# A change to a kernel

A Trainium2 kernel in raw Bass. Each change is traced through the code before it is run; then its result is given, and at the end why.

## The inputs

From the reference program:

~~~python
kernel_name = 'mk_rec_standalone_d1_rec_r8_c4a14f'
~~~

The reference program's inputs, by name, type and shape:

~~~text
r_edge_index: int32 [2, 125000]
r_cate_features: int32 [5, 125000]
L0_rec_cont_features: float32 [8, 125000]
L0_rec_node_emb: float32 [62500, 64]
L0_rec_cate_table: float32 [1250, 64]
L0_rec_Wc: float32 [320, 64]
L0_rec_bc: float32 [64]
L0_rec_ln1_g: float32 [64]
L0_rec_ln1_b: float32 [64]
L0_rec_bn_g: float32 [8]
L0_rec_bn_b: float32 [8]
L0_rec_Wq: float32 [8, 64]
L0_rec_bq: float32 [64]
L0_rec_ln2_g: float32 [64]
L0_rec_ln2_b: float32 [64]
L0_rec_Wm: float32 [128, 64]
L0_rec_bm: float32 [64]
L0_rec_ln3_g: float32 [64]
L0_rec_ln3_b: float32 [64]
L0_rec_Wf: float32 [192, 1]
L0_rec_bf: float32 [1]
~~~

## The kernel

This version passes the check below. Parts that the changes do not touch are left out, as marked.

~~~python
import concourse.bass as bass
from concourse import mybir
from contextlib import ExitStack
import numpy as np
N = 62500
D = 64
E = 125000
OFF = 1250
CATE = 5
CONT = 8
LAYERS = 3
EPS = 1e-5
P = 125
COLS = E // P
HI = N // P
HALF = COLS // 2
TOP = 8
ROUND = 2 * TOP
ROUNDS_MAX = -(-HALF // TOP)
RS = 12
LISTW = (ROUNDS_MAX + 1) * ROUND
FILL_SRC = -float(2 ** 25)
FILL_DST = -float(2 ** 25) + 65534.0
SB = 1000
TILES = SB // P
NSB = E // SB
BLK = 500
NB = SB // BLK
KT = OFF // P
NKT = CATE * KT
RING = 10
GR = 4
TB = BLK // P
PRIME = 1
GSTEP = 10
XROWS = 6 * CONT
XPARTS = ((0, 0), (0, 1), (0, 2), (1, 0), (1, 1), (2, 0))
F_MAX = 13
def rec_kernel(nc, src_e, dst_e, cate, cont, node_emb, tableT, Wc, bc, ln1_g, ln1_b, bn_g, bn_b,
               Wq6, partmask, bq, ln2_g, ln2_b, Wm, bm, ln3_g, ln3_b, Wf, bf, y):
    f32, bf16, f16, i32 = mybir.dt.float32, mybir.dt.bfloat16, mybir.dt.float16, mybir.dt.int32
    ALU, ACT, AX = mybir.AluOpType, mybir.ActivationFunctionType, mybir.AxisListType
    RMAX = bass.bass_isa.ReduceOp.max
    ds = bass.ds
    ctx = ExitStack()
    with ctx:
        def sb(name, shape, dt=f32):
            return ctx.enter_context(nc.sbuf_tensor(name, shape, dt))
        def sem(name):
            return ctx.enter_context(nc.semaphore(name))
        cate16_d = nc.dram_tensor("cate16_d", [NSB, CATE * SB], f16, kind="Internal").ap()
        cxp_d = [nc.dram_tensor(f"cxp{k}_d", [NSB, CONT * SB], bf16, kind="Internal").ap() for k in range(3)]
        u_d = [nc.dram_tensor(f"u{l}_d", [N, 4], f32, kind="Internal").ap() for l in range(LAYERS)]
        out_d = nc.dram_tensor("out_d", [N, 2], f32, kind="Internal").ap()
        yd_d = nc.dram_tensor("yd_d", [E, 1], f32, kind="Internal").ap()
        def views(area):
            at = [0]
            def take(shape, dt=f32):
                words = int(np.prod(shape[1:])) * (2 if dt in (f16, bf16) else 4) // 4
                v = area[0:shape[0], at[0]:at[0] + words]
                at[0] += words
                assert at[0] <= area.shape[1], (at[0], area.shape)
                if dt != f32:
                    v = v.bitcast(dt)
                if len(shape) > 2:
                    names = "abcd"[:len(shape) - 1]
                    v = v.rearrange(f"p ({' '.join(names)}) -> p {' '.join(names)}", **dict(zip(names, shape[1:])))
                return v
            return take
        wide = sb("wide", [128, 15500])
        take = views(wide)
        cont_f = take([P, CONT, SB])
        cate_i = take([P, CATE * SB], i32)
        cate_h = take([P, CATE * SB], f16)
        take = views(wide)
        take([P, CONT * SB])
        cont_part = take([P, CONT, SB], bf16)
        take = views(wide)
        tabT = take([D, OFF])
        Tf = take([P, KT, CATE, D])
        take = views(wide)
        onehot = [take([P, SB], f16) for _ in range(RING)]
        cate_b = [take([P, CATE, SB], f16) for _ in range(2)]
        lo_part = [take([D, BLK]) for _ in range(NB)]
        SD = [take([128, BLK]) for _ in range(NB)]
        R = [take([128, BLK]) for _ in range(NB)]
        cx = [take([XROWS, SB], bf16) for _ in range(2)]
        listmem = sb("listmem", [P, 5 * LISTW])
        take = views(listmem)
        col_key = take([P, 2, HALF])
        valid = take([P, COLS], i32)
        dst_f = take([P, COLS])
        packed = views(listmem)([P, 5, LISTW], i32)
        CH = 20
        NCH = HI // CH
        nodemem = sb("nodemem", [P, 2 * CH * D])
        take = views(nodemem)
        nchunk = [take([P, CH, D]) for _ in range(2)]
# ... lines 99 to 142 left out
        bstat = sb("bstat", [P, 4, CONT])
        sqj = sb("sqj", [P, SB])
        bnp = sb("bnp", [P, 2, CONT])
        onesm = sb("onesm", [P, P])
        pidx_i = sb("pidx_i", [P, 1], i32)
        pidx = sb("pidx", [P, 1])
        wc = sb("wc", [D, CATE, D])
        wsum = sb("wsum", [128, 8])
        T16 = sb("T16", [P, KT, CATE, 2 * D], f16)
        bcb = sb("bcb", [P, D])
        tmax = sb("tmax", [128, 2])
        sc_i = sb("sc_i", [128, 2], i32)
# ... lines 155 to 159 left out
        bqr = sb("bqr", [1, D])
        one1 = sb("one1", [1, 1])
        bqc = sb("bqc", [128, 1])
# ... lines 163 to 173 left out
        X = [[sb(f"X{q}{b}", [128, BLK]) for b in range(NB)] for q in range(2)]
        SQ = [sb(f"SQ{b}", [128, BLK]) for b in range(NB)]
        ZB = [sb(f"ZB{b}", [P, TB, D + 1]) for b in range(NB)]
        ZQ = [sb(f"ZQ{b}", [P, TB, D]) for b in range(NB)]
        var3 = sb("var3", [P, COLS])
        num3 = sb("num3", [P, COLS])
        bank = [ctx.enter_context(nc.psum_tensor(f"bank{k}", [128, 512], f32)) for k in range(8)]
        psA = [[bank[2 * q + b] for b in range(NB)] for q in range(2)]
        acc = [bank[4], bank[5]]
        psCV, psZ = bank[6], bank[7]
        psT, psX, psO, psS = [bank[0], bank[1]], [bank[2], bank[3]], [bank[4], bank[5]], bank[6]
        s_ends, s_cate, s_cont, s_par, s_tabT = sem("ends_loaded"), sem("cate_loaded"), sem("cont_loaded"), sem("params_loaded"), sem("tabT_loaded")
        s_w4 = sem("w4_loaded")
        s_nch = [sem(f"nodes_loaded{k}") for k in range(2)]
        s_iota, s_dve, s_id = sem("iotas_ready"), sem("dve_chain"), sem("ident_ready")
        s_xt, s_xs, s_xo = sem("nodes_transposed"), sem("nodesT_copied"), sem("nodes_projected")
        s_cmax, s_call, s_nr = sem("counts_ready"), sem("counts_reduced"), sem("rounds_ready")
        s_cateh, s_cxp, s_store = sem("cate16_ready"), sem("features_part_ready"), sem("scratch_stored")
        s_bs, s_bt, s_bsq, s_sqs, s_bv = sem("bn_sums"), sem("bn_totals"), sem("bn_centred"), sem("bn_squares"), sem("bn_sqrt")
        s_wc, s_tps, s_tev = sem("wc_ready"), sem("T_product"), sem("T_copied")
        s_tmax, s_tall, s_bqp, s_bqd = sem("tmax_ready"), sem("tmax_reduced"), sem("bq_ready"), sem("bq_column")
# ... lines 195 to 210 left out
        s_sslot, s_sg, s_sout = sem("src_slots_ready"), [sem("s_gathered0"), sem("s_gathered1")], sem("ys_copied")
        s_own = {e: sem(f"carries_waits_{e}") for e in ("dve", "pool", "sp", "pe")}
        t_cate = [sem(f"t_cate_loaded{q}") for q in range(2)]
        t_cx = [sem(f"t_cx_loaded{q}") for q in range(2)]
# ... lines 215 to 224 left out
        BACK = TOP + PRIME
        block = ctx.enter_context(nc.Block())
        def rows(v, n, parts):
            return v.rearrange("(o c) -> o c", o=1).broadcast_to([parts, n])
        NPAR = 17
        PASS_SB = RS + 2
        TAIL = 1 + len(passes) * PASS_SB
        def schedule(eng, body, between):
            body(0, 0, 0, prev=False)
            for n in range(len(passes)):
                i0 = 1 + n * PASS_SB
                with eng.Fori(0, RS // 2) as it:
                    body(2 * it + i0, 1, it + i0 // 2, graph=(n, 2 * it))
                    body(2 * it + (i0 + 1), 0, it + (i0 + 1) // 2, graph=(n, 2 * it + 1))
                between(n)
                body(i0 + RS, 1, (i0 + RS) // 2, nodes=n)
                body(i0 + RS + 1, 0, (i0 + RS + 1) // 2)
            with eng.Fori(0, (NSB - TAIL - 2) // 2) as it:
                body(2 * it + TAIL, 1, it + TAIL // 2)
                body(2 * it + (TAIL + 1), 0, it + (TAIL + 1) // 2)
            body(NSB - 2, 1, (NSB - 2) // 2)
            body(NSB - 1, 0, (NSB - 1) // 2, last=True)
        @block.sync
        def _(sp):
            sp.dma_start(cate_i, cate).then_inc(s_cate, 16)
            sp.dma_start(cont_f, cont.rearrange("s (c k) -> s c k", c=CONT)).then_inc(s_cont, 16)
            def par(dst, src):
                sp.dma_start(dst, src).then_inc(s_par, 16)
            par(wc[:, :, :], Wc.rearrange("d (c k) -> d c k", c=CATE))
            par(bcb[:, :], rows(bc, D, P))
            par(bnp[:, 0, :], rows(bn_g, CONT, P))
            par(bnp[:, 1, :], rows(bn_b, CONT, P))
            par(wq6[:, :], Wq6)
            par(pmask[:, :], partmask)
            par(bqr[:, :], rows(bq, D, 1))
            for k, (g, b) in enumerate(((ln1_g, ln1_b), (ln2_g, ln2_b))):
                par(g12[D * k:D * k + D, :], g.rearrange("(c o) -> c o", o=1))
                par(b12[D * k:D * k + D, :], b.rearrange("(c o) -> c o", o=1))
            par(wm[:, 0:D], Wm)
            for k, v in enumerate((ln3_g, ln3_b, Wf[2 * D:3 * D], bm)):
                par(v3[:, k, :], rows(v, D, 128))
            par(bfb[:, :], rows(bf, 1, P))
            sp.wait_ge(s_cateh, 1)
            sp.dma_start(cate16_d, cate_h).then_inc(s_store, 16)
            for k in range(3):
                sp.wait_ge(s_cxp, k + 1)
                sp.dma_start(cxp_d[k].rearrange("s (c k) -> s c k", c=CONT), cont_part).then_inc(s_store, 16)
            sp.wait_ge(s_store, 64)
            sp.dma_start(tabT, tableT).then_inc(s_tabT, 16)
            def load(i, q):
                sp.dma_start(cate_b[q],
                             cate16_d[ds(i, 1), :].broadcast_to([P, CATE * SB]).rearrange("p (c k) -> p c k", c=CATE)).then_inc(t_cate[q], 16)
                for g, (a, _) in enumerate(XPARTS):
                    sp.dma_start(cx[q][g * CONT:(g + 1) * CONT, :],
                                 cxp_d[a][ds(i, 1), :].rearrange("o (c k) -> (o c) k", c=CONT)).then_inc(t_cx[q], 16)
            sp.wait_ge(s_prep, 1)
            load(0, 0)
            load(1, 1)
            def body(i, q, u, prev=True, graph=None, nodes=None, last=False):
                if not prev or last:
                    return
                sp.wait_ge(t_oh, i * NKT)
                sp.sem_inc(s_own["sp"], 1)
                sp.wait_ge(t_C, i * NB)
                sp.sem_inc(s_own["sp"], 1)
                load(i + 1, 1 - q)
            schedule(sp, body, lambda n: None)
            sp.wait_ge(s_y, 1)
            sp.dma_start(y, ys[:, :]).then_inc(s_out, 16)
            sp.wait_ge(s_out, 16)
        @block.gpsimd
        def _(pool):
            G = nc.gpsimd
# ... lines 298 to 301 left out
            pool.wait_ge(s_id, 1)
            G.affine_select(out=ident[:, :], in_=ident[:, :], compare_op=ALU.not_equal, fill=1.0, base=0,
                            pattern=[[-1, P]], channel_multiplier=1).then_inc(s_id, 1)
            pool.wait_ge(s_cmax, 1)
            G.partition_all_reduce(call[:, :], cmax[:, :], P, RMAX).then_inc(s_call, 1)
            pool.wait_ge(s_tmax, 1)
            G.partition_all_reduce(tmax[:, 1:2], tmax[:, 0:1], 128, RMAX).then_inc(s_tall, 1)
            pool.wait_ge(s_nr, 1)
            rounds = pool.value_load(nround[0:1, 1:2], min_val=RS, max_val=ROUNDS_MAX)
            def gather(out, table, index, done):
                G.indirect_dma_start(out=out, out_offset=None, in_=table,
                                     in_offset=bass.IndirectOffsetOnAxis(index, 0)).then_inc(done, 16)
            for l in range(LAYERS):
                k = passes[l + 1]
                pool.wait_ge(s_umax, l + 1)
                G.partition_all_reduce(umax[:, 1:2], umax[:, 0:1], P, RMAX).then_inc(s_uall, 1)
                pool.wait_ge(s_utab, l + 1)
                pool.dma_start(u_d[l].rearrange("(p h) k -> p h k", p=P), utab).then_inc(s_ust, 16)
# ... lines 320 to 331 left out
            pool.wait_ge(s_outst, 16)
            pool.dma_start(dlast[:, :], out_d[N - 1:N, 1:2].broadcast_to([P, 1])).then_inc(s_dl, 16)
            G.memset(yd[:, :], 0.0).then_inc(s_ydf, 1)
            pool.wait_ge(s_dl, 16)
# ... lines 336 to 372 left out
            def src_out(c, q):
                pool.wait_ge(s_sg[q], (c - q) * (8 * GSTEP))
                pool.sem_inc(s_own["pool"], 1)
                G.tensor_copy(ys[:, ds((c - 2) * GSTEP, GSTEP)], gs[q][:, :, 0]).then_inc(s_sout, 1)
                pool.wait_ge(s_sout, c - 1)
                pool.sem_inc(s_own["pool"], 1)
            NSTEP = COLS // GSTEP
# ... lines 380 to 386 left out
        @block.tensor
        def _(pe):
            mm = nc.tensor.matmul
            for k in range(2):
                pe.wait_ge(s_bs, k + 1)
                mm(psS[0:P, 8 * k:8 * k + CONT], lhsT=onesm[:, :], rhs=bstat[:, k, :], start=True, stop=True).then_inc(s_bt, 1)
            pe.wait_ge(s_id, 2)
            pe.wait_ge(s_w4, 65)
            groups = [(c, g) for c in range(NCH) for g in range(0, CH // 2, 4)]
            def project(m):
                c, g = groups[m]
                npair = min(4, CH // 2 - g)
                pe.wait_ge(s_xs, m + 1)
                for t in range(npair):
                    hi2 = c * CH + 2 * (g + t)
                    o = psO[hi2 * 2 // 500]
                    last = mm(o[0:P, hi2 * 2 % 500:hi2 * 2 % 500 + 4], lhsT=xT[m % 2][:, t * P:(t + 1) * P], rhs=w4[:, :],
                              start=True, stop=True, skip_group_check=True)
                last.then_inc(s_xo, 1)
            for m, (c, g) in enumerate(groups):
                if g == 0:
                    pe.wait_ge(s_nch[c % 2], 16 * (c // 2 + 1))
                if m >= 2:
                    pe.wait_ge(s_xs, m - 1)
                for t in range(min(4, CH // 2 - g)):
                    last = nc.tensor.transpose(psX[m % 2][0:128, t * P:(t + 1) * P],
                                               nchunk[c % 2][:, 2 * (g + t):2 * (g + t) + 2, :].rearrange("p h d -> p (h d)"), ident[:, :])
                last.then_inc(s_xt, 1)
                if m:
                    project(m - 1)
            project(len(groups) - 1)
            pe.wait_ge(s_bqp, 1)
            mm(psS[D:2 * D, 16:17], lhsT=bqr[:, :], rhs=one1[:, :], start=True, stop=True).then_inc(s_bqd, 1)
            pe.wait_ge(s_wc, 1)
            pe.wait_ge(s_tabT, 16)
            for j in range(KT):
                if j >= 2:
                    pe.wait_ge(s_tev, j - 1)
                mm(psT[j % 2][0:P, 0:CATE * D], lhsT=tabT[:, j * P:(j + 1) * P], rhs=wc[:, :, :].rearrange("d c k -> d (c k)"),
                   start=True, stop=True).then_inc(s_tps, 1)
            pe.wait_ge(s_ready, 1)
            pe.wait_ge(s_nr, 1)
            rounds = pe.value_load(nround[0:1, 0:1], min_val=1, max_val=ROUNDS_MAX)
            pe.wait_ge(s_prep, 1)
            def zero_product(c, start):
                return mm(acc[c][0:P, 0:HI], lhsT=zero_l[:, :], rhs=iota16[:, :], start=start, stop=not start,
                          skip_group_check=True)
            def pass_start(n):
                if n:
                    pe.wait_ge(s_accz, n)
                for c in range(2):
                    zero_product(c, True)
# ... lines 439 to 450 left out
            def feature_product(i, q, u, b, prev):
# ... lines 452 to 458 left out
                mm(psCV[D:2 * D, 0:BLK], lhsT=wqx[:, :], rhs=cx[q][:, b * BLK:(b + 1) * BLK],
                   start=True, stop=True).then_inc(t_C, 1)
            def variances(i, b):
                pe.wait_ge(t_sq, i * NB + (b + 1))
                if b == 0:
                    pe.wait_ge(t_Cfree, i * NB + (NB + PRIME))
                else:
                    pe.wait_ge(t_ln, i * NB + (b + PRIME))
                mm(psCV[:, 0:BLK], lhsT=blockones[:, :], rhs=SQ[b][:, :], start=True, stop=True).then_inc(t_V, 1)
            def last_product(i, b):
                pe.wait_ge(t_R, i * NB + (b + 1 + PRIME))
# ... lines 470 to 473 left out
                last.then_inc(t_Z, 1)
            def body(i, q, u, prev=True, graph=None, nodes=None, last=False):
                if not prev:
                    pass_start(0)
                for kt in range(NKT):
                    c, j = kt // KT, kt % KT
                    pe.wait_ge(t_oh, i * NKT + (kt + 1))
                    for b in range(NB):
                        if kt == 0:
                            pe.wait_ge(t_Afree, i * NB + (b + 1))
                        ins = mm(psA[q][b][:, 0:BLK], lhsT=T16[:, j, c, :], rhs=onehot[kt % RING][:, b * BLK:(b + 1) * BLK],
                                 start=kt == 0, stop=kt == NKT - 1)
                        if kt == NKT - 1 and b == 0:
                            ins.then_inc(t_A, 1)
                    ins.then_inc(t_ohfree, 1)
                    if graph and kt % 3 == 2:
                        graph_tile(graph[0], graph[1], kt // 3)
                    if prev and kt in (6, 12):
                        variances(i - 1, int(kt == 12))
                    if kt in (18, 31):
                        feature_product(i, q, u, int(kt == 31), prev)
                    if prev and kt in (25, 34):
                        last_product(i - 1, int(kt == 34))
            def between(n):
                with pe.If(rounds > RS):
                    with pe.Fori(RS, rounds) as r:
                        for t in range(ROUND):
                            graph_tile(n, r, t)
                for c in range(2):
                    ins = zero_product(c, False)
                ins.then_inc(s_pass, 1)
                if n + 1 < len(passes):
                    pass_start(n + 1)
# ... lines 507 to 512 left out
        def _(act):
            A = nc.scalar.activation
            act.dma_start(ends[:, 0, :], src_e).then_inc(s_ends, 16)
            act.dma_start(ends[:, 1, :], dst_e).then_inc(s_ends, 16)
            act.wait_ge(s_w4, 1)
            for k in range(2):
                for c in range(2):
                    act.dma_start(w4[D * k:D * k + D, 2 * k + c:2 * k + c + 1],
                                  Wf[c * D:(c + 1) * D].rearrange("(d o) -> d o", o=1)).then_inc(s_w4, 16)
            for c in range(2):
                act.dma_start(nchunk[c], node_emb[:, c * CH * D:(c + 1) * CH * D].rearrange("p (c d) -> p c d", d=D)).then_inc(s_nch[c], 16)
            for c in range(CONT):
                act.wait_ge(s_bsq, c + 1)
                if c:
                    act.wait_ge(s_sqs, c)
                A(sqj[:, :], cont_f[:, c, :], ACT.Square, accum_out=bstat[:, 1, c:c + 1]).then_inc(s_sqs, 1)
            act.wait_ge(s_bv, 1)
            A(bstat[:, 3, :], bstat[:, 2, :], ACT.Sqrt).then_inc(s_bv, 1)
            per = -(-(CH // 2) // 4)
            for m in range(NCH * per):
                c, g = m // per, m % per
                w = min(4, CH // 2 - 4 * g) * P
                act.wait_ge(s_xt, m + 1)
                if m >= 2:
                    act.wait_ge(s_xo, m - 1)
                A(xT[m % 2][:, 0:w], psX[m % 2][:, 0:w], ACT.Copy).then_inc(s_xs, 1)
                if g == per - 1 and c + 2 < NCH:
                    act.dma_start(nchunk[c % 2], node_emb[:, (c + 2) * CH * D:(c + 3) * CH * D].rearrange("p (c d) -> p c d", d=D)).then_inc(s_nch[c % 2], 16)
            act.wait_ge(s_nr, 1)
            rounds = act.value_load(nround[0:1, 0:1], min_val=1, max_val=ROUNDS_MAX)
            act.wait_ge(s_prep, 1)
            def feature_evac(i, q, b, prev=True):
                act.wait_ge(t_C, i * NB + (b + 1))
                if prev:
                    act.wait_ge(t_xn, (i - 1) * NB + PRIME)
                A(X[q][b][D:2 * D, :], psCV[D:2 * D, 0:BLK], ACT.Identity, bias=bqc[D:2 * D, :]).then_inc(t_Cfree, 1)
            def lo_copy(i, q, b):
                if b == 0:
                    act.wait_ge(t_A, i + 1)
                else:
                    act.wait_ge(t_ohfree, i * NKT + (NKT + RING))
                act.wait_ge(t_x, i * NB + PRIME)
                A(lo_part[b], psA[q][b][D:2 * D, 0:BLK], ACT.Copy, scale=sc_i[0:D, 0:1].bitcast(f32)).then_inc(t_lo, 1)
            def square(i, q, b):
                act.wait_ge(t_x, i * NB + (b + 1 + PRIME))
                act.wait_ge(t_Cfree, i * NB + (b + 1 + PRIME))
                act.wait_ge(t_V, i * NB + PRIME)
                A(SQ[b][:, :], X[q][b][:, :], ACT.Square).then_inc(t_sq, 1)
            def rstd(i, b):
                act.wait_ge(t_V, i * NB + (b + 1 + PRIME))
                act.wait_ge(t_R, i * NB + PRIME)
                A(SD[b], psCV[:, 0:BLK], ACT.Ln, bias=eps[:, :]).then_inc(t_ln, 1)
                act.wait_ge(t_ln, i * NB + (b + 1 + PRIME))
                A(SD[b], SD[b], ACT.Exp, scale=-0.5).then_inc(t_sd, 1)
            def relu(i, b):
                act.wait_ge(t_xn, i * NB + (b + 1 + PRIME))
                act.wait_ge(t_Z, i * NB + PRIME)
                A(R[b], SD[b], ACT.Relu, scale=g12[:, :], bias=b12[:, :]).then_inc(t_R, 1)
            def last_square(i, b):
                act.wait_ge(t_zb, i * NB + (b + 1 + PRIME))
                act.wait_ge(t_red, i * NB + PRIME)
                A(ZQ[b][:, :, :], ZB[b][:, :, 0:D], ACT.Square).then_inc(t_zq, 1)
            def graph_tile(n, r, t):
                k = passes[n]
# ... lines 577 to 583 left out
                ins.then_inc(s_lo[k], 1)
            def body(i, q, u, prev=True, graph=None, nodes=None, last=False):
                if not prev:
                    feature_evac(i, q, 0, False)
                    feature_evac(i, q, 1, False)
                    return
                order = {0: lambda: lo_copy(i - 1, 1 - q, 0), 1: lambda: lo_copy(i - 1, 1 - q, 1),
                         2: lambda: square(i - 1, 1 - q, 0), 4: lambda: square(i - 1, 1 - q, 1),
                         8: lambda: rstd(i - 1, 0), 14: lambda: rstd(i - 1, 1),
                         19: lambda: feature_evac(i, q, 0), 21: lambda: relu(i - 1, 0), 28: lambda: relu(i - 1, 1),
                         32: lambda: feature_evac(i, q, 1), 40: lambda: last_square(i - 1, 0), 46: lambda: last_square(i - 1, 1)}
                for kt in range(NKT):
                    if kt in order:
                        order[kt]()
                    if graph and graph[0] and kt % 3 == 2 and kt < 3 * ROUND:
                        graph_tile(graph[0], graph[1], kt // 3)
                    if nodes == 0 and kt == 8:
                        act.wait_ge(s_degm, 1)
                        A(degm[:, :], degm[:, :], ACT.Sqrt).then_inc(s_degs, 1)
            def between(n):
                if n:
                    with act.If(rounds > RS):
                        with act.Fori(RS, rounds) as r:
                            for t in range(ROUND):
                                graph_tile(n, r, t)
# ... lines 609 to 619 left out
        def _(dve):
            V = nc.vector
            chain = [0]
            def link(ins):
                chain[0] += 1
                ins.then_inc(s_dve, 1)
                dve.wait_ge(s_dve, chain[0])
            V.memset(w4[:, :], 0.0).then_inc(s_w4, 1)
            V.memset(onesm[:, :], 1.0)
            for x in primed:
                dve.sem_inc(x, PRIME)
            dve.sem_inc(t_ohfree, RING)
            dve.sem_inc(t_Afree, 2 * NB)
            for k in passes:
                dve.sem_inc(s_ohu[k], GR)
                dve.sem_inc(s_hi[k], PRIME)
            for k in passes[1:]:
                dve.sem_inc(s_lo[k], BACK)
            dve.wait_ge(s_cate, 16)
            V.tensor_copy(cate_h, cate_i).then_inc(s_cateh, 1)
            dve.wait_ge(s_cont, 16)
            V.tensor_reduce(bstat[:, 0, :], cont_f, AX.X, ALU.add).then_inc(s_bs, 1)
            dve.wait_ge(s_bt, 1)
            link(V.tensor_scalar(bstat[:, 0, :], psS[0:P, 0:CONT], 1.0 / E, None, ALU.mult))
            for c in range(CONT):
                V.tensor_scalar(cont_f[:, c, :], cont_f[:, c, :], bstat[:, 0, c:c + 1], None, ALU.subtract).then_inc(s_bsq, 1)
            dve.wait_ge(s_iota, 3)
            V.tensor_copy(pidx[:, :], pidx_i[:, :])
# ... lines 648 to 655 left out
            link(V.tensor_reduce(cnt[:, :], valid.rearrange("p (h c) -> p h c", h=2), AX.X, ALU.add))
            V.tensor_reduce(cmax[:, :], cnt[:, :], AX.X, ALU.max).then_inc(s_cmax, 1)
            flat = "p h c -> p (h c)"
            V.memset(keys[:, 0, :, :], FILL_SRC)
# ... lines 660 to 665 left out
            dve.wait_ge(s_call, 1)
            link(V.tensor_scalar(nround[:, 2:3], call[:, :], float(TOP - 1), float(TOP), ALU.add, ALU.max))
            link(V.tensor_scalar(nround[:, 0:1], nround[:, 2:3], 3, None, ALU.arith_shift_right))
            V.tensor_scalar(nround[:, 1:2], nround[:, 0:1], float(RS), None, ALU.max).then_inc(s_nr, 1)
            dve.wait_ge(s_nr, 1)
            rounds = dve.value_load(nround[0:1, 0:1], min_val=1, max_val=ROUNDS_MAX)
            dve.wait_ge(s_sqs, CONT)
            dve.sem_inc(s_bs, 1)
            dve.wait_ge(s_bt, 2)
            V.tensor_scalar(bstat[:, 2, :], psS[0:P, 8:8 + CONT], 1.0 / E, EPS, ALU.mult, ALU.add).then_inc(s_bv, 1)
            dve.wait_ge(s_bv, 2)
            link(V.reciprocal(bstat[:, 3, :], bstat[:, 3, :]))
            dve.wait_ge(s_par, 16 * NPAR)
            link(V.tensor_tensor(bnp[:, 0, :], bnp[:, 0, :], bstat[:, 3, :], ALU.mult))
            for c in range(CONT):
                ins = V.tensor_scalar(cont_f[:, c, :], cont_f[:, c, :], bnp[:, 0, c:c + 1], bnp[:, 1, c:c + 1], ALU.mult, ALU.add)
            link(ins)
            link(V.tensor_copy(cont_part, cont_f))
            dve.sem_inc(s_cxp, 1)
            def centre(w, parts, n):
                m = wsum[0:parts, 0:1]
                link(V.tensor_reduce(m, w, AX.X, ALU.add))
                link(V.tensor_scalar(m, m, 1.0 / n, None, ALU.mult))
                link(V.tensor_scalar(w, w, m, None, ALU.subtract))
            m5 = wsum[0:D, 0:CATE]
            link(V.tensor_reduce(m5, wc[:, :, :], AX.X, ALU.add))
            link(V.tensor_scalar(m5, m5, 1.0 / D, None, ALU.mult))
            link(V.tensor_tensor(wc[:, :, :], wc[:, :, :],
                                 m5.rearrange("p (c o) -> p c o", o=1).broadcast_to([D, CATE, D]), ALU.subtract))
            dve.sem_inc(s_wc, 1)
            V.memset(one1[:, :], 1.0)
            centre(bqr[:, :], 1, D)
            dve.sem_inc(s_bqp, 1)
            link(V.tensor_tensor(cont_f, cont_f, cont_part, ALU.subtract))
            dve.wait_ge(s_store, 32)
            link(V.tensor_copy(cont_part, cont_f))
            dve.sem_inc(s_cxp, 1)
            centre(bcb[:, :], P, D)
            centre(wm[:, 0:D], 128, D)
            centre(wq6[:, :], XROWS, D)
            link(V.tensor_copy(wqp[:, 0, :], wq6[:, :]))
            link(V.tensor_tensor(wq6[:, :], wq6[:, :], wqp[:, 0, :], ALU.subtract))
            link(V.tensor_copy(wqp[:, 1, :], wq6[:, :]))
            link(V.tensor_tensor(wqp[:, 2, :], wq6[:, :], wqp[:, 1, :], ALU.subtract))
            link(V.tensor_scalar(wqr[:, :], wqp[:, 0, :], pmask[:, 0:1], None, ALU.mult))
            link(V.scalar_tensor_tensor(wqr[:, :], wqp[:, 1, :], pmask[:, 1:2], wqr[:, :], ALU.mult, ALU.add))
# ... lines 712 to 716 left out
            link(V.tensor_tensor(cont_f, cont_f, cont_part, ALU.subtract))
            dve.wait_ge(s_store, 48)
            link(V.tensor_copy(cont_part, cont_f))
            dve.sem_inc(s_cxp, 1)
# ... lines 721 to 724 left out
            centre(brow[:, 0:D], P, D)
            link(V.tensor_tensor(wtmp[0:P, :], brow[:, 0:D], gw[0:P, :], ALU.mult))
            link(V.tensor_reduce(brow[:, D:D + 1], wtmp[0:P, :], AX.X, ALU.add))
            link(V.tensor_tensor(wtmp[0:P, :], v3[0:P, 1, :], v3[0:P, 2, :], ALU.mult))
            link(V.tensor_reduce(k0[:, 0:1], wtmp[0:P, :], AX.X, ALU.add))
            link(V.tensor_tensor(k0[:, 1:2], k0[:, 0:1], bfb[:, :], ALU.add))
            dve.wait_ge(s_bqd, 1)
            V.tensor_copy(bqc[D:2 * D, :], psS[D:2 * D, 16:17])
            def power_scale(bits, top):
                link(V.tensor_scalar(bits[:, 0:1], top.bitcast(i32), 0x7F800000, None, ALU.bitwise_and))
                link(V.tensor_scalar(bits[:, 0:1], bits[:, 0:1], -float(F_MAX * 2 ** 23), float(2 ** 23), ALU.add, ALU.max))
                link(V.tensor_scalar(bits[:, 1:2], bits[:, 0:1], -1.0, 254.0 * 2 ** 23, ALU.mult, ALU.add))
            link(V.memset(tmax[:, :], 0.0))
            for j in range(KT):
                dve.wait_ge(s_tps, j + 1)
                V.tensor_copy(Tf[:, j, :, :], psT[j % 2][0:P, 0:CATE * D].rearrange("p (c d) -> p c d", c=CATE)).then_inc(s_tev, 1)
            dve.wait_ge(s_tev, KT)
            link(V.memset(Tf[0:1, 0, :, :], 0.0))
            link(V.tensor_tensor(Tf[:, :, 0, :], Tf[:, :, 0, :],
                                 bcb[:, :].rearrange("p (o d) -> p o d", o=1).broadcast_to([P, KT, D]), ALU.add))
            V.tensor_reduce(tmax[0:P, 0:1], Tf, AX.XYZ, ALU.max, apply_absolute_value=True).then_inc(s_tmax, 1)
            dve.wait_ge(s_xo, NCH * -(-(CH // 2) // 4))
            for c in range(2):
                link(V.tensor_copy(xnode[:, :, c * (HI // 2):(c + 1) * (HI // 2)],
                                   psO[c][0:P, 0:HI].rearrange("p (h a) -> p a h", a=2)))
            dve.wait_ge(s_tall, 1)
            power_scale(sc_i, tmax[:, 1:2])
            Tv = Tf.rearrange("p j c d -> p (j c) d")
            T16v = T16[:, :, :, :].rearrange("p j c d -> p (j c) d")
            link(V.tensor_scalar(Tv, Tv, sc_i[0:P, 1:2].bitcast(f32), None, ALU.mult))
            link(V.tensor_copy(T16v[:, :, 0:D], Tv))
            link(V.tensor_tensor(T16v[:, :, D:2 * D], Tv, T16v[:, :, 0:D], ALU.subtract))
            dve.wait_ge(s_store, 64)
            dve.sem_inc(s_prep, 1)
            PACK_STEPS = 22
            MAGIC = 1.5 * 2 ** 23
            def pack_round(r):
                n = [0]
                def done(ins):
                    n[0] += 1
                    ins.then_inc(s_ext, 1)
                def wait():
                    dve.wait_ge(s_ext, r * PACK_STEPS + (n[0] + PRIME))
                def step(ins):
                    done(ins)
                    wait()
# ... lines 771 to 818 left out
            def node_steps(n):
# ... lines 820 to 822 left out
                def first():
                    dve.wait_ge(s_pass, n + 1)
                    if n == 0:
                        V.tensor_scalar(degm[:, :], acc[0][0:P, 0:HI], 1.0, None, ALU.max).then_inc(s_degm, 1)
                        V.tensor_scalar(dis[:, :], acc[0][0:P, 0:HI], 0.0, None, ALU.is_gt).then_inc(s_accz, 1)
                    else:
# ... lines 829 to 838 left out
                    def inverse():
                        dve.wait_ge(s_degs, 1)
                        link(V.reciprocal(degm[:, :], degm[:, :]))
# ... lines 842 to 846 left out
                if n < LAYERS:
                    add(lambda: link(V.tensor_tensor(un[:, :, :], src[:, :, :], both(dis), ALU.mult)))
                    add(lambda: V.tensor_reduce(umax[:, 0:1], un[:, :, :], AX.XY, ALU.max, apply_absolute_value=True).then_inc(s_umax, 1))
                    for _ in range(8):
                        add(lambda: None)
                    def scale():
                        dve.wait_ge(s_uall, n + 1)
                        power_scale(us_i, umax[:, 1:2])
                        if n:
                            dve.wait_ge(s_ust, 16 * n)
# ... lines 857 to 864 left out
                    def out():
                        dve.wait_ge(s_ust, 16 * LAYERS)
                        V.tensor_copy(otab.rearrange("p h a -> p a h"), outn[:, :, :]).then_inc(s_outt, 1)
                    add(out)
                return steps
            def shift(q, count):
                dve.wait_ge(t_cate[q], count)
                V.tensor_scalar(cate_b[q], cate_b[q], pidx[:, 0:1], None, ALU.subtract).then_inc(t_cm, 1)
            def add_parts(i, q, b):
                dve.wait_ge(t_lo, i * NB + (b + 1))
                V.scalar_tensor_tensor(X[q][b][0:D, :], psA[q][b][0:D, 0:BLK], sc_i[0:D, 0:1].bitcast(f32),
                                       lo_part[b], ALU.mult, ALU.add).then_inc(t_x, 1)
            def free_bank(i, b):
                dve.wait_ge(t_x, i * NB + (b + 1 + PRIME))
                dve.sem_inc(t_Afree, 1)
            def normalise(i, q, b):
                dve.wait_ge(t_sd, i * NB + (b + 1 + PRIME))
                V.tensor_tensor(SD[b], X[q][b][:, :], SD[b], ALU.mult).then_inc(t_xn, 1)
            def last_bias(i, b):
                dve.wait_ge(t_Z, i * NB + (b + 1 + PRIME))
                dve.wait_ge(t_zq, i * NB + PRIME)
                V.tensor_tensor(ZB[b][:, :, :], psZ[0:P, 0:TB * (D + 1)].rearrange("p (t d) -> p t d", t=TB),
                                brow[:, :].rearrange("p (o d) -> p o d", o=1).broadcast_to([P, TB, D + 1]), ALU.add).then_inc(t_zb, 1)
            def last_numerator(i, b):
                dve.wait_ge(t_zb, i * NB + (b + 1 + PRIME))
                V.tensor_copy(num3[:, ds(i * TILES + b * TB, TB)], ZB[b][:, :, D])
            def last_variance(i, b):
                dve.wait_ge(t_zq, i * NB + (b + 1 + PRIME))
                V.tensor_reduce(var3[:, ds(i * TILES + b * TB, TB)], ZQ[b][:, :, :], AX.X, ALU.add).then_inc(t_red, 1)
            def body(i, q, u, prev=True, graph=None, nodes=None, last=False):
                if not prev:
                    shift(0, 16)
                if graph and graph[0] == 0:
                    pack_round(graph[1])
                order = {}
                if prev:
                    j, p = i - 1, 1 - q
                    order = {1: lambda: add_parts(j, p, 0), 2: lambda: free_bank(j, 0), 3: lambda: add_parts(j, p, 1),
                             4: lambda: free_bank(j, 1),
                             18: lambda: normalise(j, p, 0), 23: lambda: normalise(j, p, 1),
                             35: lambda: last_bias(j, 0), 36: lambda: last_numerator(j, 0),
                             43: lambda: last_bias(j, 1), 44: lambda: last_numerator(j, 1),
                             45: lambda: last_variance(j, 0), 49: lambda: last_variance(j, 1)}
                steps = node_steps(nodes) if nodes is not None else []
                dve.wait_ge(t_cm, i + 1)
                for kt in range(NKT):
                    c, jj = kt // KT, kt % KT
                    dve.wait_ge(t_ohfree, i * NKT + (kt + 1))
                    V.tensor_scalar(onehot[kt % RING], cate_b[q][:, c, :], float(P * jj), None, ALU.is_equal).then_inc(t_oh, 1)
                    if kt in order:
                        order[kt]()
                    if graph and kt % 3 == 0 and kt < 3 * ROUND:
                        graph_tile(graph[0], graph[1], kt // 3)
                    if kt >= 5 and kt - 5 < len(steps):
                        steps[kt - 5]()
                    if kt == 40 and not last:
                        shift(1 - q, (u + (2 if q else 1)) * 16)
            def between(n):
                with dve.If(rounds > RS):
                    with dve.Fori(RS, rounds) as r:
                        if n == 0:
                            pack_round(r)
                        for t in range(ROUND):
                            graph_tile(n, r, t)
# ... lines 929 to 942 left out
def kernel(**inputs):
# ... lines 944 to 964 left out
    for name, x in arrays.items():
        args.append(nc.dram_tensor(f"in_{name}", x.shape, _mybir.dt.from_np(x.dtype), kind="ExternalInput").ap())
    args.append(nc.dram_tensor("out_y", (P, COLS), _mybir.dt.float32, kind="ExternalOutput").ap())
# ... lines 968 to 971 left out
~~~

## The check

Each version is built for the chip and then run in the instruction-level simulator with its race detector on. The run must end, and the outputs must be finite and agree with the reference within bounds. A version can fail by a data race, a semaphore race, a deadlock, NaN or inf, wrong values, a read of memory that it has not written, or a refusal by the build. The simulator fills memory that was never written with NaN and refuses most reads of bytes that still belong to an earlier tile. The race detector takes semaphore waits and drains, with what follows from them, as order. Queue order serves between TensorE's matmuls and transposes, except in the row-tile case below; on another engine it does not order a compute instruction's write after an earlier compute instruction's read, whatever the distance. It also counts as data races, when nothing orders them, two engines on one PSUM bank and 32-partition quadrant, reads included; two matmuls from different row tiles of one tiling mode into one bank and quadrant; and two Pool instructions in which different Q7 cores both read or both write the same 16 partitions, the cores being counted from each operand's start partition. A wait on an engine's compute instruction covers its earlier compute instructions. Most reads of SBUF or PSUM bytes last written under another tensor's name are refused, padding included.

## Change 1, to the kernel above

~~~diff
--- before.py
+++ after.py
@@ -35,6 +35,7 @@
 GSTEP = 10
 XROWS = 6 * CONT
 XPARTS = ((0, 0), (0, 1), (0, 2), (1, 0), (1, 1), (2, 0))
+BN_CHUNKS = (6, 11)
 F_MAX = 13
 def rec_kernel(nc, src_e, dst_e, cate, cont, node_emb, tableT, Wc, bc, ln1_g, ln1_b, bn_g, bn_b,
                Wq6, partmask, bq, ln2_g, ln2_b, Wm, bm, ln3_g, ln3_b, Wf, bf, y):
@@ -76,9 +77,6 @@
         take([P, CONT * SB])
         cont_part = take([P, CONT, SB], bf16)
         take = views(wide)
-        tabT = take([D, OFF])
-        Tf = take([P, KT, CATE, D])
-        take = views(wide)
         onehot = [take([P, SB], f16) for _ in range(RING)]
         cate_b = [take([P, CATE, SB], f16) for _ in range(2)]
         lo_part = [take([D, BLK]) for _ in range(NB)]
@@ -86,6 +84,9 @@
         R = [take([128, BLK]) for _ in range(NB)]
         cx = [take([XROWS, SB], bf16) for _ in range(2)]
         listmem = sb("listmem", [P, 5 * LISTW])
+        take = views(listmem)
+        tabT = take([D, OFF])
+        Tf = take([P, KT, CATE, D])
         take = views(listmem)
         col_key = take([P, 2, HALF])
         valid = take([P, COLS], i32)
@@ -183,7 +184,7 @@
         psCV, psZ = bank[6], bank[7]
         psT, psX, psO, psS = [bank[0], bank[1]], [bank[2], bank[3]], [bank[4], bank[5]], bank[6]
         s_ends, s_cate, s_cont, s_par, s_tabT = sem("ends_loaded"), sem("cate_loaded"), sem("cont_loaded"), sem("params_loaded"), sem("tabT_loaded")
-        s_w4 = sem("w4_loaded")
+        s_w4, s_first = sem("w4_loaded"), sem("wc_bc_loaded")
         s_nch = [sem(f"nodes_loaded{k}") for k in range(2)]
         s_iota, s_dve, s_id = sem("iotas_ready"), sem("dve_chain"), sem("ident_ready")
         s_xt, s_xs, s_xo = sem("nodes_transposed"), sem("nodesT_copied"), sem("nodes_projected")
@@ -226,7 +227,7 @@
         block = ctx.enter_context(nc.Block())
         def rows(v, n, parts):
             return v.rearrange("(o c) -> o c", o=1).broadcast_to([parts, n])
-        NPAR = 17
+        NPAR = 15
         PASS_SB = RS + 2
         TAIL = 1 + len(passes) * PASS_SB
         def schedule(eng, body, between):
@@ -246,12 +247,13 @@
             body(NSB - 1, 0, (NSB - 1) // 2, last=True)
         @block.sync
         def _(sp):
+            sp.dma_start(wc[:, :, :], Wc.rearrange("d (c k) -> d c k", c=CATE)).then_inc(s_first, 16)
+            sp.dma_start(bcb[:, :], rows(bc, D, P)).then_inc(s_first, 16)
+            sp.dma_start(tabT, tableT).then_inc(s_tabT, 16)
             sp.dma_start(cate_i, cate).then_inc(s_cate, 16)
             sp.dma_start(cont_f, cont.rearrange("s (c k) -> s c k", c=CONT)).then_inc(s_cont, 16)
             def par(dst, src):
                 sp.dma_start(dst, src).then_inc(s_par, 16)
-            par(wc[:, :, :], Wc.rearrange("d (c k) -> d c k", c=CATE))
-            par(bcb[:, :], rows(bc, D, P))
             par(bnp[:, 0, :], rows(bn_g, CONT, P))
             par(bnp[:, 1, :], rows(bn_b, CONT, P))
             par(wq6[:, :], Wq6)
@@ -269,8 +271,6 @@
             for k in range(3):
                 sp.wait_ge(s_cxp, k + 1)
                 sp.dma_start(cxp_d[k].rearrange("s (c k) -> s c k", c=CONT), cont_part).then_inc(s_store, 16)
-            sp.wait_ge(s_store, 64)
-            sp.dma_start(tabT, tableT).then_inc(s_tabT, 16)
             def load(i, q):
                 sp.dma_start(cate_b[q],
                              cate16_d[ds(i, 1), :].broadcast_to([P, CATE * SB]).rearrange("p (c k) -> p c k", c=CATE)).then_inc(t_cate[q], 16)
@@ -302,10 +302,10 @@
             pool.wait_ge(s_id, 1)
             G.affine_select(out=ident[:, :], in_=ident[:, :], compare_op=ALU.not_equal, fill=1.0, base=0,
                             pattern=[[-1, P]], channel_multiplier=1).then_inc(s_id, 1)
+            pool.wait_ge(s_tmax, 1)
+            G.partition_all_reduce(tmax[:, 1:2], tmax[:, 0:1], 128, RMAX).then_inc(s_tall, 1)
             pool.wait_ge(s_cmax, 1)
             G.partition_all_reduce(call[:, :], cmax[:, :], P, RMAX).then_inc(s_call, 1)
-            pool.wait_ge(s_tmax, 1)
-            G.partition_all_reduce(tmax[:, 1:2], tmax[:, 0:1], 128, RMAX).then_inc(s_tall, 1)
             pool.wait_ge(s_nr, 1)
             rounds = pool.value_load(nround[0:1, 1:2], min_val=RS, max_val=ROUNDS_MAX)
             def gather(out, table, index, done):
@@ -387,23 +387,35 @@
         @block.tensor
         def _(pe):
             mm = nc.tensor.matmul
-            for k in range(2):
-                pe.wait_ge(s_bs, k + 1)
-                mm(psS[0:P, 8 * k:8 * k + CONT], lhsT=onesm[:, :], rhs=bstat[:, k, :], start=True, stop=True).then_inc(s_bt, 1)
+            pe.wait_ge(s_wc, 1)
+            pe.wait_ge(s_tabT, 16)
+            for j in range(KT):
+                if j >= 2:
+                    pe.wait_ge(s_tev, j - 1)
+                mm(psT[j % 2][0:P, 0:CATE * D], lhsT=tabT[:, j * P:(j + 1) * P], rhs=wc[:, :, :].rearrange("d c k -> d (c k)"),
+                   start=True, stop=True).then_inc(s_tps, 1)
             pe.wait_ge(s_id, 2)
             pe.wait_ge(s_w4, 65)
             groups = [(c, g) for c in range(NCH) for g in range(0, CH // 2, 4)]
             def project(m):
                 c, g = groups[m]
-                npair = min(4, CH // 2 - g)
                 pe.wait_ge(s_xs, m + 1)
-                for t in range(npair):
+                for t in range(min(4, CH // 2 - g)):
                     hi2 = c * CH + 2 * (g + t)
                     o = psO[hi2 * 2 // 500]
                     last = mm(o[0:P, hi2 * 2 % 500:hi2 * 2 % 500 + 4], lhsT=xT[m % 2][:, t * P:(t + 1) * P], rhs=w4[:, :],
                               start=True, stop=True, skip_group_check=True)
                 last.then_inc(s_xo, 1)
+            def bn_total(k):
+                pe.wait_ge(s_bs, k + 1)
+                mm(psS[0:P, 8 * k:8 * k + CONT], lhsT=onesm[:, :], rhs=bstat[:, k, :], start=True, stop=True).then_inc(s_bt, 1)
             for m, (c, g) in enumerate(groups):
+                if (c, g) == (BN_CHUNKS[0], 0):
+                    bn_total(0)
+                if (c, g) == (BN_CHUNKS[1], 0):
+                    bn_total(1)
+                    pe.wait_ge(s_bqp, 1)
+                    mm(psS[D:2 * D, 16:17], lhsT=bqr[:, :], rhs=one1[:, :], start=True, stop=True).then_inc(s_bqd, 1)
                 if g == 0:
                     pe.wait_ge(s_nch[c % 2], 16 * (c // 2 + 1))
                 if m >= 2:
@@ -415,15 +427,6 @@
                 if m:
                     project(m - 1)
             project(len(groups) - 1)
-            pe.wait_ge(s_bqp, 1)
-            mm(psS[D:2 * D, 16:17], lhsT=bqr[:, :], rhs=one1[:, :], start=True, stop=True).then_inc(s_bqd, 1)
-            pe.wait_ge(s_wc, 1)
-            pe.wait_ge(s_tabT, 16)
-            for j in range(KT):
-                if j >= 2:
-                    pe.wait_ge(s_tev, j - 1)
-                mm(psT[j % 2][0:P, 0:CATE * D], lhsT=tabT[:, j * P:(j + 1) * P], rhs=wc[:, :, :].rearrange("d c k -> d (c k)"),
-                   start=True, stop=True).then_inc(s_tps, 1)
             pe.wait_ge(s_ready, 1)
             pe.wait_ge(s_nr, 1)
             rounds = pe.value_load(nround[0:1, 0:1], min_val=1, max_val=ROUNDS_MAX)
@@ -521,23 +524,26 @@
                                   Wf[c * D:(c + 1) * D].rearrange("(d o) -> d o", o=1)).then_inc(s_w4, 16)
             for c in range(2):
                 act.dma_start(nchunk[c], node_emb[:, c * CH * D:(c + 1) * CH * D].rearrange("p (c d) -> p c d", d=D)).then_inc(s_nch[c], 16)
-            for c in range(CONT):
-                act.wait_ge(s_bsq, c + 1)
-                if c:
-                    act.wait_ge(s_sqs, c)
-                A(sqj[:, :], cont_f[:, c, :], ACT.Square, accum_out=bstat[:, 1, c:c + 1]).then_inc(s_sqs, 1)
-            act.wait_ge(s_bv, 1)
-            A(bstat[:, 3, :], bstat[:, 2, :], ACT.Sqrt).then_inc(s_bv, 1)
             per = -(-(CH // 2) // 4)
             for m in range(NCH * per):
                 c, g = m // per, m % per
                 w = min(4, CH // 2 - 4 * g) * P
+                if (c, g) == (BN_CHUNKS[0] + 1, 0):
+                    for f in range(CONT):
+                        act.wait_ge(s_bsq, f + 1)
+                        if f:
+                            act.wait_ge(s_sqs, f)
+                        A(sqj[:, :], cont_f[:, f, :], ACT.Square, accum_out=bstat[:, 1, f:f + 1]).then_inc(s_sqs, 1)
                 act.wait_ge(s_xt, m + 1)
                 if m >= 2:
                     act.wait_ge(s_xo, m - 1)
                 A(xT[m % 2][:, 0:w], psX[m % 2][:, 0:w], ACT.Copy).then_inc(s_xs, 1)
                 if g == per - 1 and c + 2 < NCH:
                     act.dma_start(nchunk[c % 2], node_emb[:, (c + 2) * CH * D:(c + 3) * CH * D].rearrange("p (c d) -> p c d", d=D)).then_inc(s_nch[c % 2], 16)
+                if (c, g) == (BN_CHUNKS[1], per - 1):
+                    act.wait_ge(s_bv, 1)
+                    A(bstat[:, 3, :], bstat[:, 2, :], ACT.Sqrt).then_inc(s_bv, 1)
+            nc.scalar.preload_act_table_set("natural_log_exp_and_others")
             act.wait_ge(s_nr, 1)
             rounds = act.value_load(nround[0:1, 0:1], min_val=1, max_val=ROUNDS_MAX)
             act.wait_ge(s_prep, 1)
@@ -600,6 +606,7 @@
                     if nodes == 0 and kt == 8:
                         act.wait_ge(s_degm, 1)
                         A(degm[:, :], degm[:, :], ACT.Sqrt).then_inc(s_degs, 1)
+                        nc.scalar.preload_act_table_set("natural_log_exp_and_others")
             def between(n):
                 if n:
                     with act.If(rounds > RS):
@@ -635,8 +642,41 @@
                 dve.sem_inc(s_hi[k], PRIME)
             for k in passes[1:]:
                 dve.sem_inc(s_lo[k], BACK)
+            def centre(w, parts, n):
+                m = wsum[0:parts, 0:1]
+                link(V.tensor_reduce(m, w, AX.X, ALU.add))
+                link(V.tensor_scalar(m, m, 1.0 / n, None, ALU.mult))
+                link(V.tensor_scalar(w, w, m, None, ALU.subtract))
+            def power_scale(bits, top):
+                link(V.tensor_scalar(bits[:, 0:1], top.bitcast(i32), 0x7F800000, None, ALU.bitwise_and))
+                link(V.tensor_scalar(bits[:, 0:1], bits[:, 0:1], -float(F_MAX * 2 ** 23), float(2 ** 23), ALU.add, ALU.max))
+                link(V.tensor_scalar(bits[:, 1:2], bits[:, 0:1], -1.0, 254.0 * 2 ** 23, ALU.mult, ALU.add))
+            dve.wait_ge(s_first, 32)
+            m5 = wsum[0:D, 0:CATE]
+            link(V.tensor_reduce(m5, wc[:, :, :], AX.X, ALU.add))
+            link(V.tensor_scalar(m5, m5, 1.0 / D, None, ALU.mult))
+            link(V.tensor_tensor(wc[:, :, :], wc[:, :, :],
+                                 m5.rearrange("p (c o) -> p c o", o=1).broadcast_to([D, CATE, D]), ALU.subtract))
+            dve.sem_inc(s_wc, 1)
+            centre(bcb[:, :], P, D)
+            link(V.memset(tmax[:, :], 0.0))
+            for j in range(KT):
+                dve.wait_ge(s_tps, j + 1)
+                V.tensor_copy(Tf[:, j, :, :], psT[j % 2][0:P, 0:CATE * D].rearrange("p (c d) -> p c d", c=CATE)).then_inc(s_tev, 1)
+            dve.wait_ge(s_tev, KT)
+            link(V.memset(Tf[0:1, 0, :, :], 0.0))
+            link(V.tensor_tensor(Tf[:, :, 0, :], Tf[:, :, 0, :],
+                                 bcb[:, :].rearrange("p (o d) -> p o d", o=1).broadcast_to([P, KT, D]), ALU.add))
+            V.tensor_reduce(tmax[0:P, 0:1], Tf, AX.XYZ, ALU.max, apply_absolute_value=True).then_inc(s_tmax, 1)
             dve.wait_ge(s_cate, 16)
             V.tensor_copy(cate_h, cate_i).then_inc(s_cateh, 1)
+            dve.wait_ge(s_tall, 1)
+            power_scale(sc_i, tmax[:, 1:2])
+            Tv = Tf.rearrange("p j c d -> p (j c) d")
+            T16v = T16[:, :, :, :].rearrange("p j c d -> p (j c) d")
+            link(V.tensor_scalar(Tv, Tv, sc_i[0:P, 1:2].bitcast(f32), None, ALU.mult))
+            link(V.tensor_copy(T16v[:, :, 0:D], Tv))
+            link(V.tensor_tensor(T16v[:, :, D:2 * D], Tv, T16v[:, :, 0:D], ALU.subtract))
             dve.wait_ge(s_cont, 16)
             V.tensor_reduce(bstat[:, 0, :], cont_f, AX.X, ALU.add).then_inc(s_bs, 1)
             dve.wait_ge(s_bt, 1)
@@ -682,17 +722,6 @@
             link(ins)
             link(V.tensor_copy(cont_part, cont_f))
             dve.sem_inc(s_cxp, 1)
-            def centre(w, parts, n):
-                m = wsum[0:parts, 0:1]
-                link(V.tensor_reduce(m, w, AX.X, ALU.add))
-                link(V.tensor_scalar(m, m, 1.0 / n, None, ALU.mult))
-                link(V.tensor_scalar(w, w, m, None, ALU.subtract))
-            m5 = wsum[0:D, 0:CATE]
-            link(V.tensor_reduce(m5, wc[:, :, :], AX.X, ALU.add))
-            link(V.tensor_scalar(m5, m5, 1.0 / D, None, ALU.mult))
-            link(V.tensor_tensor(wc[:, :, :], wc[:, :, :],
-                                 m5.rearrange("p (c o) -> p c o", o=1).broadcast_to([D, CATE, D]), ALU.subtract))
-            dve.sem_inc(s_wc, 1)
             V.memset(one1[:, :], 1.0)
             centre(bqr[:, :], 1, D)
             dve.sem_inc(s_bqp, 1)
@@ -700,7 +729,6 @@
             dve.wait_ge(s_store, 32)
             link(V.tensor_copy(cont_part, cont_f))
             dve.sem_inc(s_cxp, 1)
-            centre(bcb[:, :], P, D)
             centre(wm[:, 0:D], 128, D)
             centre(wq6[:, :], XROWS, D)
             link(V.tensor_copy(wqp[:, 0, :], wq6[:, :]))
@@ -730,30 +758,10 @@
             link(V.tensor_tensor(k0[:, 1:2], k0[:, 0:1], bfb[:, :], ALU.add))
             dve.wait_ge(s_bqd, 1)
             V.tensor_copy(bqc[D:2 * D, :], psS[D:2 * D, 16:17])
-            def power_scale(bits, top):
-                link(V.tensor_scalar(bits[:, 0:1], top.bitcast(i32), 0x7F800000, None, ALU.bitwise_and))
-                link(V.tensor_scalar(bits[:, 0:1], bits[:, 0:1], -float(F_MAX * 2 ** 23), float(2 ** 23), ALU.add, ALU.max))
-                link(V.tensor_scalar(bits[:, 1:2], bits[:, 0:1], -1.0, 254.0 * 2 ** 23, ALU.mult, ALU.add))
-            link(V.memset(tmax[:, :], 0.0))
-            for j in range(KT):
-                dve.wait_ge(s_tps, j + 1)
-                V.tensor_copy(Tf[:, j, :, :], psT[j % 2][0:P, 0:CATE * D].rearrange("p (c d) -> p c d", c=CATE)).then_inc(s_tev, 1)
-            dve.wait_ge(s_tev, KT)
-            link(V.memset(Tf[0:1, 0, :, :], 0.0))
-            link(V.tensor_tensor(Tf[:, :, 0, :], Tf[:, :, 0, :],
-                                 bcb[:, :].rearrange("p (o d) -> p o d", o=1).broadcast_to([P, KT, D]), ALU.add))
-            V.tensor_reduce(tmax[0:P, 0:1], Tf, AX.XYZ, ALU.max, apply_absolute_value=True).then_inc(s_tmax, 1)
             dve.wait_ge(s_xo, NCH * -(-(CH // 2) // 4))
             for c in range(2):
                 link(V.tensor_copy(xnode[:, :, c * (HI // 2):(c + 1) * (HI // 2)],
                                    psO[c][0:P, 0:HI].rearrange("p (h a) -> p a h", a=2)))
-            dve.wait_ge(s_tall, 1)
-            power_scale(sc_i, tmax[:, 1:2])
-            Tv = Tf.rearrange("p j c d -> p (j c) d")
-            T16v = T16[:, :, :, :].rearrange("p j c d -> p (j c) d")
-            link(V.tensor_scalar(Tv, Tv, sc_i[0:P, 1:2].bitcast(f32), None, ALU.mult))
-            link(V.tensor_copy(T16v[:, :, 0:D], Tv))
-            link(V.tensor_tensor(T16v[:, :, D:2 * D], Tv, T16v[:, :, 0:D], ALU.subtract))
             dve.wait_ge(s_store, 64)
             dve.sem_inc(s_prep, 1)
             PACK_STEPS = 22
~~~

### Trace

1. The diff, in order.
 - `BN_CHUNKS = (6, 11)` is added.
 - `tabT` and `Tf` leave `wide` for `listmem`.
 - `s_first` is new; `NPAR` goes from 17 to 15.
 - SP: the `wc`, `bcb` and `tabT` loads come first; the `s_store` 64 wait before `tabT` goes.
 - Pool: the `tmax` reduction moves before the `call` reduction.
 - PE: the T products (banks 0, 1) come first. The batch-norm totals and the `bqr` product (bank 6) move inside the transpose loop.
 - ACT: the squares move to chunk 7, the `Sqrt` to the end of chunk 11. Two table preloads are added.
 - DVE: the `wc`/`bcb` centring and the whole T16 preparation move to the front.

2. Space. `ROUNDS_MAX` = ceil(500/8) = 63 and `LISTW` = 64*16 = 1024, so `listmem` has 5120 words. `tabT` takes 1250 and `Tf` takes 10*5*64 = 3200, in all 4450. The assertion in `take` holds, and the allocation does not grow.

3. Parameter counts. Two `par` calls are removed. Those left are 2 for `bnp`, then `wq6`, `pmask`, `bqr`, 4 for `g12`/`b12`, `wm`, 4 for `v3` and `bfb`: 2+3+4+1+4+1 = 15. This agrees with `NPAR = 15`. The two first loads give `s_first` 32 together, and `dve.wait_ge(s_first, 32)` asks for both in full.

4. T products. DVE centres `wc` through `link`, then raises `s_wc`. PE waits for that and for `s_tabT` 16. Trips j=0 and 1 write banks 0 and 1; j=2 waits `s_tev` 1, the copy out of bank 0; j=9 waits `s_tev` 8. DVE copies after `s_tps` j+1. Each bank is handed over by a wait, and DVE and PE are never in the same bank together.

5. Is `tmax` ready for its all-reduce? `link(V.memset(tmax...))` comes first. The reduction over `Tf` follows `dve.wait_ge(s_tev, KT)` and two linked operations, and increments `s_tmax`. Pool now serves `s_tmax` before `s_cmax`. DVE waits `s_tall` before it produces `s_cmax`, so the new Pool order matches and neither engine blocks the other.

6. Does `listmem` conflict with its other users? `tabT` covers words 0 to 1249 and `Tf` 1250 to 4449; `col_key`, `valid` and `dst_f` cover 0 to 2999. A DVE writer of those after T16 would be behind the linked last read of `Tf`, and behind `s_tps` 10 for PE's reads of `tabT`. The writers of `col_key` are in omitted lines. DVE waits `s_iota` 3, and three Pool iotas stand unprinted; if one of them fills `col_key`, nothing printed orders it with SP's early DMA into `tabT`. This stays open, as a possible race only.

7. Loop geometry for the interleaving. HI = 500, CH = 20, NCH = 25. PE's groups per chunk are g = 0, 4, 8, three in all; ACT has `per` = ceil(10/4) = 3. So m = 18 is chunk 6 group 0, m = 21 is chunk 7 group 0, m = 33 is chunk 11 group 0 and m = 35 is chunk 11's last group.

8. First total. At m=18 PE runs `bn_total(0)` before its transposes and waits `s_bs` 1. DVE reaches that reduction after the T work and `s_cont`, needing nothing from m ≥ 18. PE then gives `s_bt` 1, and DVE produces the mean and eight `s_bsq` increments. PE continues with m = 18, 19, 20. ACT evacuates through m=20 and then, before its m=21 `s_xt` wait, does the eight squares. This part advances. PE's transposes of m = 21 and 22 may run ahead; m=23 waits `s_xs` 22, which comes once the squares are done.

9. Second total. At m=33 PE enters `bn_total(1)` before any transpose of chunk 11. It waits `s_bs` 2. DVE raises this after `s_sqs` 8 and after its value load, whose `s_nr` needs `s_call` from Pool, already reachable. PE issues the matmul, `s_bt` becomes 2, and DVE computes `bstat[:, 2, :]` and raises `s_bv` to 1. DVE next executes `dve.wait_ge(s_bv, 2)`.

10. Who gives the second `s_bv`? Only ACT's `A(bstat[:, 3, :], bstat[:, 2, :], ACT.Sqrt).then_inc(s_bv, 1)`. It now stands under `if (c, g) == (BN_CHUNKS[1], per - 1)`, that is (11, 2), m=35, after `act.wait_ge(s_xt, m + 1)` with value 36.

11. Can PE bring `s_xt` to 36? Right after `bn_total(1)`, still at (11, 0), PE executes `pe.wait_ge(s_bqp, 1)`. The transposes issued so far are m = 0 to 32, so `s_xt` is 33. ACT at m=33 waits for 34 and is stuck there, two groups short of the `Sqrt`.

12. Can `s_bqp` arrive otherwise? Its printed increment is `dve.sem_inc(s_bqp, 1)`, after `centre(bqr[:, :], 1, D)`, which follows the batch-norm reciprocal and so `dve.wait_ge(s_bv, 2)` in DVE's program. That block was not moved to the front with the `wc` centring. The cycle is closed: PE waits for DVE's `s_bqp`, DVE for ACT's `s_bv`, ACT for PE's `s_xt`. In the old order PE waited for `s_bqp` only after the last `project`, and ACT's `Sqrt` preceded all evacuations, so no such cycle existed.

13. Remaining places. In bank 6, DVE's read of columns 8 to 15 is before `s_bqp` in its program and behind `s_bv` 2, so the column-16 product would be ordered after it. The preloads name the set which, by the Trainium skill's page "ScalarE: Activation LUTs", holds both exp and ln; they touch no tensor. `T16` and `sc_i` are used only after `s_prep`, later than their linked writes.

14. Weighing. The cycle of steps 9 to 12 is met on every schedule and rests wholly on printed lines. The possible `listmem` race of step 6 would lie earlier in the run but depends on an unseen writer. The forecast is a hang at chunk 11 of the transpose loop.

Verdict before the run: it deadlocks (chance of passing: 3 in 100).

### Result

The version deadlocked.

~~~text
DeadlockException: Deadlock detected!
simulate(): machine quiescent with 11 timeline(s) still parked — deadlock:
  Core 0: DVE waits for ACT, ACT waits for PE, PE waits for DVE.
  The program has branches, so an instruction said to be still to come may never run.
  Core 0: DVE is stuck at I-11261 (Reciprocal, kernel.py:717): bn_sqrt (Sem125) is 1 and must be >= 2. ACT I-8670 (Activation, kernel.py:545) would add 1, but comes 8 instructions after I-8660, where ACT is stuck.
  Core 0: ACT is stuck at I-8660 (EventSemaphore, just before kernel.py:540): nodes_transposed (Sem112) is 33 and must be >= 34. PE I-1589 (Matmult, kernel.py:424) would add 1, but comes 5 instructions after I-1583, where PE is stuck; 41 more instructions would add to it.
  Core 0: PE is stuck at I-1583 (Matmult, kernel.py:418): bq_ready (Sem131) is 0 and must be >= 1. DVE I-11285 (EventSemaphore, just before kernel.py:728) would add 1, but comes 17 instructions after I-11261, where DVE is stuck.
  Core 0: PL is stuck at I-527 (PartitionAllReduce, kernel.py:317): umax_ready (Sem168) is 0 and must be >= 1. DVE I-12576 (TensorReduce, kernel.py:857) would add 1, but comes 651 instructions after I-11261, where DVE is stuck; 2 more instructions would add to it.
  Core 0: SP is stuck at I-75 (DMACopy, kernel.py:273): features_part_ready (Sem119) is 0 and must be >= 1.
~~~

## Trying a fix

Steps 9 to 12 found this fault. DVE holds at bn_sqrt 1 of 2, ACT at nodes_transposed 33 of 34, PE at bq_ready 0 of 1. A repair must let PE issue m=33 to 35 before that wait; the start of chunk 12 is the first printed chunk boundary that does.

~~~diff
--- before.py
+++ after.py
@@ -415,4 +415,5 @@
                 if (c, g) == (BN_CHUNKS[1], 0):
                     bn_total(1)
+                if (c, g) == (BN_CHUNKS[1] + 1, 0):
                     pe.wait_ge(s_bqp, 1)
                     mm(psS[D:2 * D, 16:17], lhsT=bqr[:, :], rhs=one1[:, :], start=True, stop=True).then_inc(s_bqd, 1)
~~~

At m=36 PE has issued transposes 0 to 35 and projections 0 to 34, so `s_xt` is due to reach 36 and `s_xo` 35. ACT's m=35 needs 36 and 34, after which the `Sqrt` frees DVE to raise `s_bqp`. The `bqr` product still runs once, so `s_bqd` keeps its count. The remaining risk is step 6: if an unprinted Pool iota fills `col_key`, the early `tabT` load in `listmem` races with it or overwrites it. Chance of passing: 66 in 100.

The patched version passed the check.

The pass confirms that one later wait, at m = 36, breaks the cycle on the simulator; the version was not run on a chip. The patch cures the fault and keeps the product in the loop. It gives up the place in chunk 11, and PE still stops at chunk 12 until DVE raises `s_bqp`. After the last `project`, where the product stood before, would also serve. The word "must" above is too strong: the cycle would also open if ACT ran its `Sqrt` before its wait at m = 33, or if DVE centred `bqr` and raised `s_bqp` before `dve.wait_ge(s_bv, 2)`. The `listmem` risk that the forecast guessed from left-out lines did not show.

## Why change 1 failed

The deciding rule comes from the code: an in-order engine stops at an unmet semaphore wait, so an increment that stands behind that wait through two other engines cannot arrive. Before the change PE reached `pe.wait_ge(s_bqp, 1)` only after all its transposes, and ACT's `Sqrt` stood before its evacuation loop. The Trainium skill's page "Debugging Trainium Hangs" names unsatisfiable waits as a cause, so a chip would hang too.

The trace in hindsight. The forecast was right, and by the true cause: steps 9 to 12 hold. Step 11's "two groups short of the `Sqrt`" counts from m = 33 to m = 35; ACT has still to evacuate m = 33, 34 and 35. One slip is in step 13, which puts DVE's read of columns 8 to 15 behind `s_bv` 2: that read is the instruction that raises `s_bv` to 1, and the wait for 2 comes after it, before `s_bqp`. The order that step 13 wants in bank 6 therefore still holds, and the patched version keeps it. Step 13 also says that `T16` and `sc_i` are used only after `s_prep`: DVE itself reads both before it, while it prepares `T16`, and `link` orders those reads after the writes. Step 6 rested on left-out lines for the writers of `col_key`; the patched version keeps `tabT` in `listmem` and passed with no race and no wrong values, so that doubt is settled for the check.

To carry over. When a wait is moved into the middle of a loop that feeds another engine, follow the awaited increment back through every wait before it, and check that none needs work which the loop does only after the moved wait, in the same trip or in a later one.
